# A change to a kernel

A Trainium2 kernel in raw Bass. Each change is traced through the code before it is run; then its result is given, and at the end why.

## The inputs

From the reference program:

~~~python
kernel_name = 'mk_xattn_ffn_d2_seqx_r8_b82d88'
~~~

The reference program's inputs, by name, type and shape:

~~~text
x: float32 [1, 1024, 128]
ctx_1024: float32 [1, 6404, 128]
L0_xattn_ln_m_g: float32 [128]
L0_xattn_ln_m_b: float32 [128]
L0_xattn_ln_l_g: float32 [128]
L0_xattn_ln_l_b: float32 [128]
L0_xattn_Wq: float32 [128, 1024]
L0_xattn_Wkv: float32 [128, 2048]
L0_xattn_Wout: float32 [1024, 128]
L0_ffn_controller: float32 [128, 32, 4]
L0_ffn_f1: float32 [128, 32, 4, 32]
L0_ffn_bias: float32 [32, 4, 32]
L0_ffn_f2: float32 [32, 4, 32, 128]
L1_xattn_w_cq: float32 [128]
L1_xattn_b_cq: float32 []
L1_xattn_w_c: float32 [128]
L1_xattn_b_c: float32 []
L1_xattn_w_q: float32 [128]
L1_xattn_b_q: float32 []
L1_xattn_W_l: float32 [128, 512]
L1_xattn_b_l: float32 [128]
L1_ffn_Wc: float32 [128, 32, 4]
L1_ffn_bc: float32 [32, 4]
L1_ffn_W1: float32 [32, 4, 128, 32]
L1_ffn_b1: float32 [32, 4, 32]
L1_ffn_W2: float32 [32, 4, 128, 32]
L1_ffn_b2: float32 [32, 4, 128]
~~~

## The kernel

This version passes the check below. Parts that the changes do not touch are left out, as marked.

~~~python
from contextlib import ExitStack
import concourse.bass as bass
from concourse import mybir
F32 = mybir.dt.float32
F16 = mybir.dt.float16
BF16 = mybir.dt.bfloat16
ALU = mybir.AluOpType
ACT = mybir.ActivationFunctionType
AX = mybir.AxisListType
P = 128
TOKENS, CONTEXT, D = 1024, 6404, 128
TOKEN_TILES = TOKENS // P
CTX_TILES = CONTEXT // P
CTX_ROWS = CTX_TILES * P
TAIL = CONTEXT - CTX_ROWS
EPS = 1e-5
HEADS, DH = 16, 64
KEYS = CONTEXT + TOKENS
# ... lines 19 to 22 left out
BANK = 512
K_CHUNKS = -(-KEYS // BANK)
# ... lines 25 to 31 left out
REST_COL = MAX_CHUNKS * 2 * BANK
# ... lines 33 to 41 left out
class Steps:
    def __init__(self, engine, sem):
        self.engine, self.sem, self.count = engine, sem, 0
# ... lines 45 to 47 left out
    def link(self, instruction):
        self.done(instruction)
        self.engine.wait_ge(self.sem, self.count)
# ... lines 51 to 55 left out
    def sb(self, name, shape, dtype=F32):
        return self.enter_context(self.nc.sbuf_tensor(f"{self.name}_{name}", shape, dtype))
# ... lines 58 to 79 left out
def norm_moments(dve, steps, ns, lo, hi, n=P):
    st = ns.stats
    a, b, var, mean = (t[0:n, lo:hi] for t in (ns.a, ns.b, ns.var, ns.mean))
    steps.done(dve.tensor_tensor(a, st[0:n, lo:hi, 1], st[0:n, lo:hi, 4], op=ALU.add))
    steps.done(dve.tensor_tensor(b, st[0:n, lo:hi, 1], st[0:n, lo:hi, 4], op=ALU.subtract))
    steps.link(dve.tensor_tensor(var, st[0:n, lo:hi, 2], st[0:n, lo:hi, 5], op=ALU.add))
    steps.done(dve.tensor_scalar(mean, a, 0.5, None, ALU.mult))
    steps.done(dve.tensor_scalar(var, var, 1.0 / D, EPS, ALU.mult, ALU.add))
    steps.link(dve.tensor_tensor(b, b, b, op=ALU.mult))
    dve.scalar_tensor_tensor(var, b, 0.25, var, ALU.mult, ALU.add).then_inc(ns.var_ready, 1)
def norm_rstd(dve, steps, ns, lo, hi, turn, n=P):
    var, std, r, a = (t[0:n, lo:hi] for t in (ns.var, ns.std, ns.rstd, ns.a))
    dve.wait_ge(ns.std_ready, turn)
    steps.link(dve.reciprocal(r, std))
    steps.link(dve.tensor_tensor(a, r, r, op=ALU.mult))
    steps.link(dve.tensor_tensor(a, a, var, op=ALU.mult))
    steps.link(dve.tensor_scalar(a, a, -0.5, 1.5, ALU.mult, ALU.add))
    steps.link(dve.tensor_tensor(r, r, a, op=ALU.mult))
def norm_sqrt(act, ns, lo, hi, turn, n=P):
    act.wait_ge(ns.var_ready, turn)
    act.activation(ns.std[0:n, lo:hi], ns.var[0:n, lo:hi], ACT.Sqrt).then_inc(ns.std_ready, 1)
def normalize(dve, out, in_, ns, t, n=P):
    return dve.tensor_scalar(out, in_, ns.mean[0:n, t:t + 1], ns.rstd[0:n, t:t + 1], ALU.subtract, ALU.mult)
# ... lines 103 to 108 left out
def stage_prepare(nc, pers, A):
    sc = Scope(nc, "prep", pers.whole)
    with sc:
        ctx = sc.sb("ctx", [P, CTX_TILES, D])
        tail = sc.sb("tail", [TAIL, D])
        lat = sc.sb("lat", [P, TOKEN_TILES, D])
# ... lines 115 to 118 left out
        full = sc.sb("full", [P, NF, BANK])
# ... lines 120 to 132 left out
        X, kvh, kvl, ident = pers.X, pers.kvh, pers.kvl, pers.ident
        def tiles_of(c):
            return [t for t in range(4 * c, min(4 * c + 4, KEY_TILES))]
        def width(c):
            return min(BANK, KEYS - c * BANK)
        block = sc.enter_context(nc.Block())
        @block.sync
        def _(sp):
            sp.dma_start(X[:, :, :], A["x"][0].rearrange("(t p) d -> p t d", p=P)).then_inc(x_in, 16)
# ... lines 142 to 145 left out
            sp.dma_start(tail[:, :], A["ctx"][0, CTX_ROWS:CONTEXT, :]).then_inc(tail_in, 16)
        @block.scalar
        def _(act):
# ... lines 149 to 158 left out
            for r in range(2):
                act.activation(pers.wk_h[:, :, r, :], wkv[:, 0:1024].rearrange("p (h d) -> p h d", d=DH), ACT.Copy)\
                   .then_inc(w_high, 1)
                act.activation(pers.wq_h[:, :, r, :], wq[:, :].rearrange("p (h d) -> p h d", d=DH), ACT.Copy)\
                   .then_inc(w_high, 1)
            act.activation(pers.wv_h[:, :], wkv[:, 1024:2048], ACT.Copy).then_inc(w_high, 1)
            act.wait_ge(g_in, 64)
            for c in range(K_CHUNKS):
# ... lines 167 to 169 left out
                w = width(c)
# ... lines 171 to 179 left out
                for o0, o1, kind in parts:
                    g, b = gains[:, kind:kind + 1], gains[:, kind + 1:kind + 2]
                    last = act.activation(full[:, c % NF, o0:o1], T[c % NF][:, o0:o1], ACT.Identity, bias=b, scale=g)
                    if o1 == w:
                        last.then_inc(full_ready, 1)
                    last = act.activation(kvh[:, c * BANK + o0:c * BANK + o1], T[c % NF][:, o0:o1], ACT.Identity,
                                          bias=b, scale=g)
# ... lines 187 to 195 left out
        def _(dve):
            steps = Steps(dve, vec)
            dve.wait_ge(x_in, 16)
            for t in range(TOKEN_TILES):
                last = dve.bn_stats(nx.stats[:, t, :], X[:, t, :])
            steps.link(last)
            norm_moments(dve, steps, nx, 0, TOKEN_TILES)
            norm_rstd(dve, steps, nx, 0, TOKEN_TILES, 1)
            for t in range(TOKEN_TILES):
                last = normalize(dve, lat[:, t, :], X[:, t, :], nx, t)
            steps.link(last)
            for t in range(TOKEN_TILES):
                last = dve.bn_stats(nl.stats[:, t, :], lat[:, t, :])
            steps.link(last)
            norm_moments(dve, steps, nl, 0, TOKEN_TILES)
            norm_rstd(dve, steps, nl, 0, TOKEN_TILES, 1)
            for n in range(CL):
# ... lines 213 to 215 left out
                steps.link(last)
                norm_moments(dve, steps, nk, n * PER, (n + 1) * PER)
            dve.wait_ge(tail_in, 16)
            steps.link(dve.bn_stats(nk.stats[0:TAIL, CTX_TILES, :], tail[:, :]))
# ... lines 220 to 222 left out
            def low_parts(c):
                dve.wait_ge(full_ready, c + 1)
                dve.wait_ge(high_ready, c + 1)
                k = slice(c * BANK, c * BANK + width(c))
                dve.tensor_tensor(kvl[:, k], full[:, c % NF, 0:width(c)], kvh[:, k], op=ALU.subtract)\
# ... lines 228 to 261 left out
def stage_attention(nc, pers, A):
    sc = Scope(nc, "att", pers.whole)
    with sc:
# ... lines 265 to 271 left out
        scores16 = [sc.sb(f"scores16_{n}", [P, 2 * BANK], BF16) for n in range(2)]
        running = [sc.sb(f"running{n}", [P, 2 * BANK], BF16) for n in range(2)]
# ... lines 274 to 276 left out
        rden = sc.sb("rden", [P, TOKEN_TILES])
        zeros = sc.sb("zeros", [P, BANK], F16)
        warm = sc.sb("warm", [1, 1])
        S = [pers.banks[:, 2 * n:2 * n + 2, :].rearrange("p b q -> p (b q)") for n in range(2)]
        X = pers.banks[:, 4:6, :]
# ... lines 282 to 293 left out
        def kwidth(c):
            return min(BANK, KEYS - c * BANK)
        def bank(c):
            return S[c % 4 // 2][:, (c % 2) * BANK:(c % 2) * BANK + kwidth(c)]
        def group(g):
            return list(range(8 * g, min(8 * g + 8, KEY_TILES)))
        def projection_order(first):
            order = []
            for c in range(REST_STEPS):
                order += [("k", c)] + ([] if first else [("rest", c)])
            order += [("k", 4), ("k", 5)] + ([] if first else [("top", 0)])
# ... lines 305 to 310 left out
        def _(pe):
            def project_k(a, c, first):
                if c >= 4:
                    pe.wait_ge(k_split, a * K_CHUNKS + c - 3)
                elif not first:
                    pe.wait_ge(k_split, a * K_CHUNKS)
                    pe.wait_ge(exp_done, EXP0 + (a - 1) * KEY_TILES)
                r = kvh[:, c * BANK:c * BANK + kwidth(c)]
                rl = kvl[:, c * BANK:c * BANK + kwidth(c)]
# ... lines 320 to 324 left out
            def project_v(a, g):
# ... lines 326 to 331 left out
                for t in group(g):
                    n = TAIL if t == FULL_TILES else P
                    o = X[0:n, g % 2, (t % 8) * DH:(t % 8 + 1) * DH]
# ... lines 335 to 339 left out
            def project_q(a, i, first):
                if not first:
                    pe.wait_ge(top_placed, a)
                r = kvh[:, LATENT_COL + i * BANK:LATENT_COL + (i + 1) * BANK]
                rl = kvl[:, LATENT_COL + i * BANK:LATENT_COL + (i + 1) * BANK]
                wh = pers.wq_h[:, dyn(a), :, :].rearrange("p a r d -> p (a r d)")
                wl = pers.wq_l[:, dyn(a), :, :].rearrange("p a r d -> p (a r d)")
                pe.matmul(X[:, i, :], wh, r, start=True, stop=False)
                pe.matmul(X[:, i, :], wh, rl, start=False, stop=False)
                pe.matmul(X[:, i, :], wl, r, start=False, stop=True).then_inc(q_projected, 1)
            def project(a, first=False):
                for what, n in projection_order(first):
                    if what == "k":
                        project_k(a, n, first)
# ... lines 354 to 357 left out
                    elif what == "q":
                        project_q(a, n, first)
                    else:
                        project_v(a, n)
            def max_slot(m, j, c, slot, ready):
# ... lines 363 to 368 left out
                par = m % 2
                lhs = qc[:, dyn(par), dyn(j * P, P)].rearrange("p a q -> p (a q)")
                for i in range(2):
                    rhs = kc[:, dyn(par), (2 * c + i) * BANK:(2 * c + i + 1) * BANK].rearrange("p a q -> p (a q)")
                    last = pe.matmul(X[:, i, :], lhs, rhs, start=True, stop=True)
                last.then_inc(max_scored, 1)
            def rest_step(m, r):
# ... lines 376 to 379 left out
                par = m % 2
                for i in range(2):
                    j = 2 * r + i
                    lhs = qc[:, dyn(par), j * P:(j + 1) * P].rearrange("p a q -> p (a q)")
                    rhs = kc[:, dyn(par), REST_COL:KEYS].rearrange("p a q -> p (a q)")
                    last = pe.matmul(X[:, i, 0:REST], lhs, rhs, start=True, stop=True)
                last.then_inc(rest_scored, 1)
            def spread_top(m):
                pe.wait_ge(top_ready, m + 1)
                for j in range(TOKEN_TILES):
                    o = X[DH:P, j // 4, (j % 4) * P:(j % 4 + 1) * P]
                    last = pe.matmul(o, top[:, j:j + 1].to_broadcast([P, DH]), ident[:, :], start=True, stop=True)
                last.then_inc(top_spread, 1)
            def score(b, t, tile, after_projection):
                if after_projection is None:
                    pe.wait_ge(exp_done, EXP0 + b * KEY_TILES + tile - 1)
                elif after_projection:
                    pe.wait_ge(k_split, (b + 2) * K_CHUNKS)
                else:
                    pe.wait_ge(exp_done, EXP0 + b * KEY_TILES)
                par = b % 2
                st = S[t % 2]
                for lhs, rhs, start in ((kc, qc, True), (kd, qd, False)):
                    w = lhs[:, dyn(par), dyn(tile * P, P)].rearrange("p a q -> p (a q)")
                    for i in range(2):
                        r = rhs[:, dyn(par), i * BANK:(i + 1) * BANK].rearrange("p a q -> p (a q)")
                        last = pe.matmul(st[:, i * BANK:(i + 1) * BANK], w, r, start=start, stop=not start)
                last.then_inc(scored, 1)
            def wait_on_zeros():
                pe.matmul(O[:, 0, 0:DH], zeros[:, 0:P], zeros[:, 0:DH], start=False, stop=False, skip_group_check=True)
            def apply_high(b, t, tile, n=P):
                par = b % 2
                high = v[0:n, dyn(par), dyn(tile), 0:DH + 1].rearrange("p a t c -> p (a t c)")
                low = v[0:n, dyn(par), dyn(tile), DH + 1:VCOLS].rearrange("p a t c -> p (a t c)")
# ... lines 414 to 432 left out
            def attend(b, with_max):
# ... lines 434 to 439 left out
                score(b, 0, 0, with_max)
                score(b, 1, 1, with_max)
                def tile_step(t, tile, slot, ready):
# ... lines 443 to 446 left out
                    score(b, t, tile + 2, None)
# ... lines 448 to 452 left out
                for t in range(LOOP_TILES, KEY_TILES):
# ... lines 454 to 456 left out
                    if t + 2 < KEY_TILES:
                        score(b, t, t + 2, None)
            pe.wait_ge(constants, 5)
            project(0, first=True)
# ... lines 461 to 473 left out
        def _(act):
            def project(a, first=False):
                par = a % 2
                for what, n in projection_order(first):
                    if what == "k":
                        act.wait_ge(k_projected, a * K_CHUNKS + n + 1)
                        o = kc[:, dyn(par), n * BANK:n * BANK + kwidth(n)].rearrange("p a q -> p (a q)")
                        act.activation(o, bank(n), ACT.Copy).then_inc(k_high, 1)
                    elif what == "q":
                        act.wait_ge(q_projected, a * 2 + n + 1)
                        o = qc[:, dyn(par), n * BANK:(n + 1) * BANK].rearrange("p a q -> p (a q)")
                        act.activation(o, X[:, n, :], ACT.Copy).then_inc(q_high, 1)
                    elif what == "v":
# ... lines 487 to 489 left out
                        o = v[:, dyn(par), whole[0]:whole[0] + w, 0:DH].rearrange("p a t c -> p (a t) c")
                        last = act.activation(o, X[:, n % 2, 0:w * DH].rearrange("p (t c) -> p t c", c=DH), ACT.Copy)
                        if w < len(group(n)):
                            o = v[0:TAIL, dyn(par), FULL_TILES, 0:DH].rearrange("p a c -> p (a c)")
                            last = act.activation(o, X[0:TAIL, n % 2, w * DH:(w + 1) * DH], ACT.Copy)
                        last.then_inc(v_high, 1)
            def copy_slot(m, j, half, c, slot):
# ... lines 497 to 503 left out
                act.activation(o[:, :], X[:, :, :].rearrange("p a q -> p (a q)"), ACT.Copy).then_inc(max_copied, 1)
            def exp(b, t, tile, n=P):
# ... lines 506 to 508 left out
                act.activation(prob[t % 2][0:n, :], S[t % 2][0:n, :], ACT.Exp, scale=SCALE).then_inc(exp_done, 1)
# ... lines 510 to 524 left out
            act.activation(warm[:, :], zeros[0:1, 0:1], ACT.Exp).then_inc(exp_done, 1)
            project(0, first=True)
# ... lines 527 to 536 left out
        def _(dve):
            def place_top(m):
                dve.wait_ge(top_spread, m + 1)
                o = qd[DH:P, dyn(m % 2), :].rearrange("p a q -> p (a q)")
                dve.tensor_scalar(o, X[DH:P, :, :].rearrange("p a q -> p (a q)"), -1.0, LIFT, ALU.mult, ALU.add)\
                   .then_inc(top_placed, 1)
            def split_k(a, c):
                par = a % 2
                dve.wait_ge(k_high, a * K_CHUNKS + c + 1)
                k = slice(c * BANK, c * BANK + kwidth(c))
                o = kd[0:DH, dyn(par), k].rearrange("p a q -> p (a q)")
                h = kc[0:DH, dyn(par), k].rearrange("p a q -> p (a q)")
                dve.tensor_tensor(o, bank(c)[0:DH, :], h, op=ALU.subtract).then_inc(k_split, 1)
            def split_v(a, g):
                par = a % 2
# ... lines 552 to 555 left out
                o = v[:, dyn(par), tt, DH + 1:VCOLS].rearrange("p a t c -> p (a t) c")
                h = v[:, dyn(par), tt, 0:DH].rearrange("p a t c -> p (a t) c")
                x = X[:, g % 2, 0:n * DH].rearrange("p (t c) -> p t c", c=DH)
                last = dve.tensor_tensor(o, x, h, op=ALU.subtract)
                if n < len(group(g)):
                    o = v[0:TAIL, dyn(par), FULL_TILES, DH + 1:VCOLS].rearrange("p a c -> p (a c)")
                    h = v[0:TAIL, dyn(par), FULL_TILES, 0:DH].rearrange("p a c -> p (a c)")
                    last = dve.tensor_tensor(o, X[0:TAIL, g % 2, n * DH:(n + 1) * DH], h, op=ALU.subtract)
                last.then_inc(v_split, 1)
            def split_q(a, i):
                par = a % 2
                dve.wait_ge(q_high, a * 2 + i + 1)
                k = slice(i * BANK, (i + 1) * BANK)
                top_half = qc[0:DH, dyn(par), k].rearrange("p a q -> p (a q)")
                low_half = qc[DH:P, dyn(par), k].rearrange("p a q -> p (a q)")
                dve.tensor_copy(qd[0:DH, dyn(par), k].rearrange("p a q -> p (a q)"), top_half).then_inc(q_split, 1)
                dve.tensor_tensor(low_half, X[DH:P, i, :], low_half, op=ALU.subtract).then_inc(q_split, 1)
            def project(a, first=False):
                for what, n in projection_order(first):
# ... lines 575 to 586 left out
            def take_slot(m, j, half, c, slot):
# ... lines 588 to 594 left out
                if c == MAX_CHUNKS - 1:
                    dve.wait_ge(max_taken, taken)
                    dve.tensor_tensor(r[:, 0:BANK], r[:, 0:BANK], r[:, BANK:2 * BANK], op=ALU.max)\
                       .then_inc(folded, 1)
                    dve.wait_ge(folded, m * TOKEN_TILES + j + 1)
                    dve.tensor_reduce(loop_max[:, dyn(j)], r[:, 0:BANK], axis=AX.X, op=ALU.max)\
                       .then_inc(max_reduced, 1)
            def rest_step(m, r):
                dve.wait_ge(rest_scored, m * REST_STEPS + r + 1)
                dve.tensor_reduce(rest_max[:, 2 * r:2 * r + 2], X[:, :, 0:REST], axis=AX.X, op=ALU.max)\
# ... lines 605 to 620 left out
            def attend(b, with_max):
# ... lines 622 to 637 left out
                r = rden[:, :].rearrange("p (b j) -> p b j", b=2)
                dve.reciprocal(r, sums[:, :, :, DH]).then_inc(inverted, 1)
                dve.wait_ge(inverted, b + 1)
                for i in range(2):
                    o = att[:, 4 * i:4 * i + 4, dyn(b * DH, DH)]
                    last = dve.tensor_tensor(o, sums[:, i, :, 0:DH], spread_columns(rden[:, 4 * i:4 * i + 4], DH),
                                             op=ALU.mult)
# ... lines 645 to 656 left out
            project(0, first=True)
# ... lines 658 to 670 left out
def stage_attention_out(nc, pers, A):
    sc = Scope(nc, "wout", pers.whole)
    KT = HEADS * DH // P
    with sc:
        wout = sc.sb("w", [P, KT, D])
        att_t = [sc.sb(f"att_t{n}", [P, KT, P]) for n in range(2)]
        T = [pers.banks[:, 2 * n:2 * n + 2, :].rearrange("p b (k q) -> p (b k) q", q=P) for n in range(2)]
        Y = [pers.banks[:, 4 + n, 0:D] for n in range(2)]
        w_in, transposed, front_copied, back_copied, multiplied, added = (
            sc.sem(n) for n in ("w_in", "transposed", "front_copied", "back_copied", "multiplied", "added"))
        X, att, ident = pers.X, pers.att, pers.ident
# ... lines 682 to 687 left out
            def transpose(j):
                if j >= 2:
                    pe.wait_ge(front_copied, j - 1)
                    pe.wait_ge(back_copied, j - 1)
                for k in range(KT):
                    last = pe.transpose(T[j % 2][:, k, :], att[:, j, k * P:(k + 1) * P], ident[:, :])
                last.then_inc(transposed, 1)
# ... lines 695 to 714 left out
        def _(act):
            for j in range(TOKEN_TILES):
                o, i = copy(act, j, 0)
                act.activation(o, i, ACT.Copy).then_inc(front_copied, 1)
        @block.vector
        def _(dve):
            for j in range(TOKEN_TILES + 1):
# ... lines 722 to 724 left out
                if j >= 1:
                    dve.wait_ge(multiplied, j)
                    dve.tensor_tensor(X[:, j - 1, :], Y[(j - 1) % 2][:, :], X[:, j - 1, :], op=ALU.add)\
                       .then_inc(added, 1)
def stage_experts(nc, pers, A, name, layer, out=None):
    sc = Scope(nc, name, pers.whole)
    second = layer == 1
    W = P // GROUP
    with sc:
        n = sc.sb("n", [P, TOKEN_TILES, D])
# ... lines 735 to 737 left out
        down = sc.sb("down", [P, EXPERTS, D])
# ... lines 739 to 749 left out
        result = sc.sb("result", [P, GROUPS, D])
        if second:
            control_bias = sc.sb("control_bias", [P, 1])
            down_bias = sc.sb("down_bias", [P, D])
# ... lines 754 to 756 left out
        B = [pers.banks[:, i, :] for i in range(NB)]
        names = ("control_in up_in down_in bias_in tie_ready vec normalized transposed copied scored picked "
                 "pick_transposed pick_copied took took_copied up_done hidden_zeroed biased_ready hidden_front hidden_back bias_transposed "
                 "bias_copied down_transposed down_copied down_done down_read result_transposed result_copied "
                 "returned added stored").split()
        s = {x: sc.sem(x) for x in names}
        X, ident = pers.X, pers.ident
        block = sc.enter_context(nc.Block())
        @block.sync
        def _(sp):
# ... lines 767 to 773 left out
            if out is not None:
                view = out[0].rearrange("(t p) d -> p t d", p=P)
                for i in range(2):
                    sp.wait_ge(s["added"], i + 1)
                    sp.dma_start(view[:, 4 * i:4 * i + 4, :], X[:, 4 * i:4 * i + 4, :]).then_inc(s["stored"], 16)
                sp.wait_ge(s["stored"], 32)
# ... lines 780 to 786 left out
        def _(act):
# ... lines 788 to 795 left out
            for i in range(2):
                act.wait_ge(s["transposed"], i + 1)
                act.activation(n_t[:, i * BANK:(i + 1) * BANK], B[i][:, :], ACT.Copy).then_inc(s["copied"], 1)
            act.wait_ge(s["bias_transposed"], 1)
            act.activation(up_bias_t[:, :], B[6][:, 0:EXPERTS], ACT.Copy).then_inc(s["bias_copied"], 1)
            if second:
                for k in range(EXPERTS // W):
                    act.wait_ge(s["down_transposed"], k + 1)
                    act.activation(down[:, 4 * k:4 * k + 4, :], B[6 + k % 2][:, :].rearrange("p (e d) -> p e d", d=D),
                                   ACT.Copy).then_inc(s["down_copied"], 1)
            for i in range(2):
                act.wait_ge(s["pick_transposed"], i + 1)
                act.activation(pick[:, 4 * i:4 * i + 4, :], B[i][:, :].rearrange("p (t c) -> p t c", c=ES), ACT.Copy)\
# ... lines 809 to 815 left out
            for k in range(EXPERTS // W):
                act.wait_ge(s["down_done"], k + 1)
                act.activation(result_t[:, k * 4 * SETS:(k + 1) * 4 * SETS, :],
                               B[k % 4][:, :].rearrange("p (c g) -> p c g", g=GROUPS), ACT.Copy)\
                   .then_inc(s["down_read"], 1)
        @block.vector
        def _(dve):
            steps = Steps(dve, s["vec"])
            for t in range(TOKEN_TILES):
                last = dve.bn_stats(ns.stats[:, t, :], X[:, t, :])
            steps.link(last)
            norm_moments(dve, steps, ns, 0, TOKEN_TILES)
            norm_rstd(dve, steps, ns, 0, TOKEN_TILES, 1)
            for t in range(TOKEN_TILES):
                normalize(dve, n[:, t, :], X[:, t, :], ns, t).then_inc(s["normalized"], 1)
# ... lines 831 to 835 left out
            for i in range(2):
                dve.wait_ge(s["scored"], i + 1)
                g = slice(i * H, (i + 1) * H)
                bias = control_bias[:, 0:1] if second else 0.0
                steps.link(dve.scalar_tensor_tensor(logits[:, g, :], B[2 + i][:, :].rearrange("p (g t) -> p g t", t=GROUP),
                                                    bias, tied, ALU.add, ALU.add))
                steps.link(dve.tensor_reduce(largest[:, g], logits[:, g, :], axis=AX.X, op=ALU.max))
# ... lines 843 to 851 left out
            for i in range(2):
                dve.wait_ge(s["up_done"], i + 1)
                e = slice(i * EXPERTS // 2, (i + 1) * EXPERTS // 2)
                dve.tensor_tensor(biased[:, e, :], B[i][:, :].rearrange("p (e g) -> p e g", g=GROUPS),
                                  spread_columns(up_bias_t[:, e], GROUPS), op=ALU.add).then_inc(s["biased_ready"], 1)
# ... lines 857 to 862 left out
            for k in range(GROUPS // 4):
                dve.wait_ge(s["result_transposed"], k + 1)
                o = result[:, 4 * k:4 * k + 4, :]
                i_ = B[4 + k % 2][:, :].rearrange("p (g d) -> p g d", d=D)
                if second:
                    if k == 0:
                        dve.wait_ge(s["bias_in"], 32)
                    b = down_bias[:, :].rearrange("p (one d) -> p one d", one=1).to_broadcast([P, 4, D])
                    dve.tensor_tensor(o, i_, b, op=ALU.add).then_inc(s["result_copied"], 1)
                else:
                    dve.tensor_copy(o, i_).then_inc(s["result_copied"], 1)
            for i in range(2):
                dve.wait_ge(s["returned"], i + 1)
                x = X[:, 4 * i:4 * i + 4, :]
                dve.tensor_tensor(x, B[6 + i][:, :].rearrange("p (t d) -> p t d", d=D), x, op=ALU.add)\
                   .then_inc(s["added"], 1)
        @block.tensor
        def _(pe):
# ... lines 881 to 886 left out
            for i in range(2):
                pe.wait_ge(s["copied"], i + 1)
                pe.matmul(B[2 + i][:, :], control[:, :], n_t[:, i * BANK:(i + 1) * BANK], start=True, stop=True)\
# ... lines 890 to 915 left out
                        last = pe.matmul(B[2 + g][:, t * ES:(t + 1) * ES], n[r, j, :], pick[r, j, :], start=True,
                                         stop=True)
                    last.then_inc(s["took"], 1)
            pe.wait_ge(s["up_in"], 16)
            pe.wait_ge(s["took_copied"], 2 * W)
            for c in range(ES):
                e, q = c // SETS, c % SETS
                o = B[e // 16][q * ESIZE:(q + 1) * ESIZE, (e % 16) * GROUPS:(e % 16 + 1) * GROUPS]
                last = pe.matmul(o, up[:, c, :], taken_t[:, :, c], start=True, stop=True)
                if c % (ES // 2) == ES // 2 - 1:
                    last.then_inc(s["up_done"], 1)
            pe.wait_ge(s["hidden_front"], 1)
            pe.wait_ge(s["hidden_back"], 1)
            if second:
                pe.wait_ge(s["down_copied"], EXPERTS // W)
            else:
                pe.wait_ge(s["down_in"], 16)
            for k in range(EXPERTS // W):
                if k >= 4:
                    pe.wait_ge(s["down_read"], k - 3)
                for e in range(4):
                    last = pe.matmul(B[k % 4][:, e * P:(e + 1) * P], down[:, 4 * k + e, :],
                                     hidden[:, 4 * k + e, :, :].rearrange("p s g -> p (s g)"), start=True, stop=True)
                last.then_inc(s["down_done"], 1)
            pe.wait_ge(s["down_read"], EXPERTS // W)
            for k in range(GROUPS // 4 + 1):
                if k < GROUPS // 4:
                    if k >= 2:
                        pe.wait_ge(s["result_copied"], k - 1)
                    for i in range(4):
                        last = pe.transpose(B[4 + k % 2][:, i * P:(i + 1) * P], result_t[:, :, 4 * k + i], ident[:, :])
                    last.then_inc(s["result_transposed"], 1)
                if k >= 1:
                    j = k - 1
                    pe.wait_ge(s["result_copied"], k)
                    for i in range(W):
                        g = 4 * j + i
                        last = pe.matmul(B[6 + j // 4][i * GROUP:(i + 1) * GROUP, (j % 4) * D:(j % 4 + 1) * D],
                                         pick_t[:, g, :], result[:, g, :], start=True, stop=True)
                    if j % 4 == 3:
                        last.then_inc(s["returned"], 1)
def stage_cross(nc, pers, A):
# ... lines 958 to 963 stand in the diff
        ctx_h = sc.sb("ctx_h", [P, QT, D], F16)
        ctx_l = sc.sb("ctx_l", [P, QT, D], F16)
        q_h = sc.sb("q_h", [P, CONTEXT], F16)
        q_l = sc.sb("q_l", [P, CONTEXT], F16)
        c = sc.sb("c", [P, TOKEN_TILES, D])
        c_t = sc.sb("c_t", [P, TOKENS])
        m_t = sc.sb("m_t", [P, TOKENS])
        m_h = sc.sb("m_h", [P, TOKENS], F16)
        m_l = sc.sb("m_l", [P, TOKENS], F16)
        w = sc.sb("w", [P, 3])
        bs = sc.sb("bs", [P, 4])
        scores = sc.sb("scores", [P, 2, CONTEXT])
        NPT = 3
        pt_h = sc.sb("pt_h", [P, NPT, BANK], F16)
        pt_l = sc.sb("pt_l", [P, NPT, BANK], F16)
# ... lines 979 to 984 stand in the diff
        c2q_t = sc.sb("c2q_t", [P, TOKENS])
        mixed_t = sc.sb("mixed_t", [P, TOKENS])
        back_t = sc.sb("back_t", [P, TOKENS])
        wl = sc.sb("wl", [P, 4, P])
        wl_t = sc.sb("wl_t", [P, 4, P])
        bl = sc.sb("bl", [P, D])
        level = sc.sb("level", [P, TOKEN_TILES])
        level_max = sc.sb("level_max", [P, 1])
        all_max = sc.sb("all_max", [P, 1])
        neg_all_max = sc.sb("neg_all_max", [P, 1])
        row_max = sc.sb("row_max", [1, P])
        one_max = sc.sb("one_max", [1, 1])
        b_att = sc.sb("b_att", [P, TOKEN_TILES])
        ones = sc.sb("ones", [P, P])
        q2c = sc.sb("q2c", [P, 1])
        rsum = sc.sb("rsum", [P, 1])
        ns = NormState(sc, "ns", TOKEN_TILES)
        B = [pers.banks[:, i, :] for i in range(8)]
        names = ("ctx_in tail_in w_in bl_in vec normalized transposed copied m_ready m_high m_split q_transposed "
                 "q_high q_split rows_high rows_split scored stored max_ready exponents probs_t probs_high probs_split "
                 "applied applied_read ready_ones wl_transposed wl_copied level_done level_ready row_ready "
                 "row_taken one_ready spread spread_read weights_ready summed summed_read c2q_ready c2q_transposed "
                 "c2q_copied factors projected added").split()
        s = {x: sc.sem(x) for x in names}
        X, ident = pers.X, pers.ident
        block = sc.enter_context(nc.Block())
        def width(k):
            return min(BANK, CONTEXT - k * BANK)
        def tiles_of(k):
            return list(range(4 * k, min(4 * k + 4, QT)))
        def rows(t):
            return TAIL if t == CTX_TILES else P
        def spans(k):
            whole = len([t for t in tiles_of(k) if t < CTX_TILES])
            out = [(0, whole * P, P)] if whole else []
# ... lines 1020 to 1025 stand in the diff
            sp.dma_start(tail[:, :], A["ctx"][0, CTX_ROWS:CONTEXT, :]).then_inc(s["tail_in"], 16)
        @block.gpsimd
        def _(pool):
            pool.memset(ones[:, :], 1.0).then_inc(s["ready_ones"], 1)
        @block.scalar
        def _(act):
            for i, v in enumerate((A["w_cq"], A["w_q"], A["w_c"])):
                act.dma_start(w[:, i:i + 1], column(v)).then_inc(s["w_in"], 16)
            for i, v in enumerate((A["b_c"], A["b_q"], A["b_cq"])):
                act.dma_start(bs[:, i:i + 1], v.partition_broadcast(P)).then_inc(s["w_in"], 16)
            act.dma_start(wl[:, :, :], A["w_l"].rearrange("o (k i) -> o k i", k=4)).then_inc(s["w_in"], 16)
            act.dma_start(bl[:, :], A["b_l"].partition_broadcast(P)).then_inc(s["bl_in"], 16)
            norm_sqrt(act, ns, 0, TOKEN_TILES, 1)
            for i in range(2):
                act.wait_ge(s["transposed"], i + 1)
                act.activation(c_t[:, i * BANK:(i + 1) * BANK], B[i][:, :], ACT.Copy).then_inc(s["copied"], 1)
            act.wait_ge(s["m_ready"], 1)
            act.activation(m_h[:, :], m_t[:, :], ACT.Copy).then_inc(s["m_high"], 1)
            act.wait_ge(s["ctx_in"], 16)
            act.wait_ge(s["tail_in"], 16)
            act.activation(ctx_h[0:TAIL, CTX_TILES, :], tail[:, :], ACT.Copy).then_inc(s["rows_high"], 1)
            for k in range(QC):
                act.wait_ge(s["q_transposed"], k + 1)
                act.activation(q_h[:, k * BANK:k * BANK + width(k)], B[2 + k % 4][:, 0:width(k)], ACT.Copy)\
                   .then_inc(s["q_high"], 1)
                t = slice(4 * k, min(4 * k + 4, CTX_TILES))
# ... lines 1052 to 1065 stand in the diff
                    x = (i * QC + k) % NPT
# ... lines 1067 to 1074 stand in the diff
                act.wait_ge(s["c2q_transposed"], i + 1)
                act.activation(c2q_t[:, i * BANK:(i + 1) * BANK], B[i][:, :], ACT.Copy).then_inc(s["c2q_copied"], 1)
        @block.vector
        def _(dve):
            steps = Steps(dve, s["vec"])
            for t in range(TOKEN_TILES):
                last = dve.bn_stats(ns.stats[:, t, :], X[:, t, :])
            steps.link(last)
            norm_moments(dve, steps, ns, 0, TOKEN_TILES)
            norm_rstd(dve, steps, ns, 0, TOKEN_TILES, 1)
            for t in range(TOKEN_TILES):
                normalize(dve, c[:, t, :], X[:, t, :], ns, t).then_inc(s["normalized"], 1)
            dve.wait_ge(s["w_in"], 16 * 7)
            steps.done(dve.tensor_tensor(bs[:, 3:4], bs[:, 0:1], bs[:, 1:2], op=ALU.add))
            dve.wait_ge(steps.sem, steps.count)
            steps.link(dve.tensor_tensor(bs[:, 3:4], bs[:, 3:4], bs[:, 2:3], op=ALU.add))
            dve.wait_ge(s["copied"], 2)
            dve.tensor_scalar(m_t[:, :], c_t[:, :], w[:, 0:1], w[:, 1:2], ALU.mult, ALU.add).then_inc(s["m_ready"], 1)
            dve.wait_ge(s["m_high"], 1)
            dve.tensor_tensor(m_l[:, :], m_t[:, :], m_h[:, :], op=ALU.subtract).then_inc(s["m_split"], 1)
            dve.wait_ge(s["rows_high"], 1)
            dve.tensor_tensor(ctx_l[0:TAIL, CTX_TILES, :], tail[:, :], ctx_h[0:TAIL, CTX_TILES, :], op=ALU.subtract)\
               .then_inc(s["rows_split"], 1)
            for k in range(QC):
                dve.wait_ge(s["q_high"], k + 1)
                r = slice(k * BANK, k * BANK + width(k))
                dve.tensor_tensor(q_l[:, r], B[2 + k % 4][:, 0:width(k)], q_h[:, r], op=ALU.subtract)\
                   .then_inc(s["q_split"], 1)
                dve.wait_ge(s["rows_high"], k + 2)
                t = slice(4 * k, min(4 * k + 4, CTX_TILES))
                dve.tensor_tensor(ctx_l[:, t, :], ctx[:, t, :], ctx_h[:, t, :], op=ALU.subtract)\
# ... lines 1106 to 1112 stand in the diff
                    dve.wait_ge(s["probs_t"], (i - 1) * QC)
                dve.tensor_scalar(scores[:, i % 2, k * BANK:k * BANK + width(k)], B[x % 4][:, 0:width(k)], 0.0, None,
                                  ALU.add, ALU.max, accum_out=chunk_max[:, k:k + 1]).then_inc(s["stored"], 1)
            def tile_max(i):
                dve.wait_ge(s["stored"], (i + 1) * QC)
                steps.link(dve.tensor_reduce(top[:, i:i + 1], chunk_max[:, :], axis=AX.X, op=ALU.max))
                dve.tensor_scalar(neg_top[:, i:i + 1], top[:, i:i + 1], -1.0, None, ALU.mult).then_inc(s["max_ready"], 1)
            def split_chunk(i, k):
                x = i * QC + k
                dve.wait_ge(s["probs_high"], x + 1)
                for lo, hi, n in spans(k):
                    last = dve.tensor_tensor(pt_l[0:n, x % NPT, lo:hi], B[4 + x % 3][0:n, lo:hi],
                                             pt_h[0:n, x % NPT, lo:hi], op=ALU.subtract)
# ... lines 1126 to 1145 stand in the diff
            dve.tensor_reduce(one_max[:, :], B[4][0:1, 0:P], axis=AX.X, op=ALU.max).then_inc(s["one_ready"], 1)
            dve.wait_ge(s["spread"], 1)
            dve.tensor_scalar(neg_all_max[:, :], B[5][:, 0:1], -1.0, None, ALU.mult).then_inc(s["spread_read"], 1)
            dve.wait_ge(s["summed"], 1)
            steps.link(dve.reciprocal(rsum[:, :], B[4][:, 0:1]))
            steps.link(dve.tensor_scalar(q2c[:, :], B[5][:, 0:1], rsum[:, 0:1], None, ALU.mult))
            steps.done(dve.tensor_scalar(back_t[:, :], c_t[:, :], q2c[:, 0:1], None, ALU.mult))
            dve.wait_ge(s["c2q_copied"], 2)
            dve.tensor_tensor(mixed_t[:, :], c_t[:, :], c2q_t[:, :], op=ALU.mult).then_inc(s["factors"], 1)
            dve.wait_ge(s["bl_in"], 16)
            for i in range(2):
                for t in range(4 * i, 4 * i + 4):
                    last = dve.tensor_tensor(X[:, t, :], X[:, t, :], bl[:, :], op=ALU.add)
            steps.link(last)
            for i in range(2):
                dve.wait_ge(s["projected"], i + 1)
                x = X[:, 4 * i:4 * i + 4, :]
                dve.tensor_tensor(x, B[2 + i][:, :].rearrange("p (t d) -> p t d", d=D), x, op=ALU.add)\
                   .then_inc(s["added"], 1)
        @block.tensor
        def _(pe):
            for t in range(TOKEN_TILES):
                pe.wait_ge(s["normalized"], t + 1)
                last = pe.transpose(B[t // 4][:, (t % 4) * P:(t % 4 + 1) * P], c[:, t, :], ident[:, :])
                if t % 4 == 3:
                    last.then_inc(s["transposed"], 1)
            pe.wait_ge(s["w_in"], 16 * 7)
            for k in range(4):
                last = pe.transpose(B[6][:, k * P:(k + 1) * P], wl[:, k, :], ident[:, :])
            last.then_inc(s["wl_transposed"], 1)
            pe.wait_ge(s["copied"], 2)
            for t in range(TOKEN_TILES):
                last = pe.matmul(B[7][:, t:t + 1], c_t[:, t * P:(t + 1) * P], w[:, 2:3], start=True, stop=True)
            last.then_inc(s["level_done"], 1)
            pe.wait_ge(s["ctx_in"], 16)
            pe.wait_ge(s["tail_in"], 16)
            for k in range(QC):
                if k >= 4:
                    pe.wait_ge(s["q_split"], k - 3)
                for t in tiles_of(k):
                    n = rows(t)
                    src = ctx[:, t, :] if t < CTX_TILES else tail[:, :]
                    last = pe.transpose(B[2 + k % 4][:, (t % 4) * P:(t % 4) * P + n], src, ident[0:n, 0:n])
                last.then_inc(s["q_transposed"], 1)
            pe.wait_ge(s["m_split"], 1)
            pe.wait_ge(s["q_split"], QC)
            pe.wait_ge(s["rows_split"], QC + 1)
            pe.wait_ge(s["wl_copied"], 1)
            def score(i, k):
                x = i * QC + k
                if x >= 4:
                    pe.wait_ge(s["stored"], x - 3)
                ch, cl = (m[:, i * P:(i + 1) * P] for m in (m_h, m_l))
                r = slice(k * BANK, k * BANK + width(k))
                o = B[x % 4][:, 0:width(k)]
                pe.matmul(o, ch, q_h[:, r], start=True, stop=False)
                pe.matmul(o, ch, q_l[:, r], start=False, stop=False)
# ... lines 1203 to 1210 stand in the diff
                    n = rows(t)
                    last = pe.transpose(B[4 + x % 3][0:n, (t % 4) * P:(t % 4 + 1) * P],
                                        scores[:, i % 2, t * P:t * P + n], ident[:, :])
# ... lines 1214 to 1241 stand in the diff
            pe.wait_ge(s["one_ready"], 1)
            pe.matmul(B[5][:, 0:1], ones[0:1, :], one_max[:, :], start=True, stop=True).then_inc(s["spread"], 1)
            pe.wait_ge(s["applied_read"], TOKEN_TILES)
            for t in range(TOKEN_TILES):
                last = pe.transpose(B[t // 4][:, (t % 4) * P:(t % 4 + 1) * P], c2q[:, t, :], ident[:, :])
                if t % 4 == 3:
                    last.then_inc(s["c2q_transposed"], 1)
            pe.wait_ge(s["weights_ready"], 1)
            for t in range(TOKEN_TILES):
                pe.matmul(B[4][:, 0:1], ones[:, :], b_att[:, t:t + 1], start=t == 0, stop=t == TOKEN_TILES - 1)
            for t in range(TOKEN_TILES):
                last = pe.matmul(B[5][:, 0:1], c[:, t, :], b_att[:, t:t + 1], start=t == 0, stop=t == TOKEN_TILES - 1)
            last.then_inc(s["summed"], 1)
            pe.wait_ge(s["factors"], 1)
            for t in range(TOKEN_TILES):
                for n, part in enumerate((c_t, c2q_t, mixed_t, back_t)):
                    last = pe.matmul(B[2 + t // 4][:, (t % 4) * D:(t % 4 + 1) * D], part[:, t * P:(t + 1) * P],
                                     wl_t[:, n, :], start=n == 0, stop=n == 3)
                if t % 4 == 3:
                    last.then_inc(s["projected"], 1)
class Persistent:
    def __init__(self, sc):
        self.whole = sc
        self.X = sc.sb("X", [P, TOKEN_TILES, D])
        self.ident = sc.sb("ident", [P, P])
        self.banks = sc.ps("banks", [P, 8, BANK])
def for_attention(pers, sc):
    pers.kvh = sc.sb("kvh", [P, KEYS], F16)
    pers.kvl = sc.sb("kvl", [P, KEYS], F16)
    pers.wk_h = sc.sb("wk_h", [P, HEADS, 2, DH], F16)
    pers.wk_l = sc.sb("wk_l", [P, HEADS, 2, DH], F16)
    pers.wq_h = sc.sb("wq_h", [P, HEADS, 2, DH], F16)
    pers.wq_l = sc.sb("wq_l", [P, HEADS, 2, DH], F16)
    pers.wv_h = sc.sb("wv_h", [P, HEADS * DH], F16)
    pers.wv_l = sc.sb("wv_l", [P, HEADS * DH], F16)
    pers.att = sc.sb("att", [P, TOKEN_TILES, HEADS * DH])
def build(nc, a, out):
    attention = dict(x=a["x"], ctx=a["ctx_1024"], ln_m_g=a["L0_xattn_ln_m_g"], ln_m_b=a["L0_xattn_ln_m_b"],
                     ln_l_g=a["L0_xattn_ln_l_g"], ln_l_b=a["L0_xattn_ln_l_b"], wq=a["L0_xattn_Wq"],
                     wkv=a["L0_xattn_Wkv"], wout=a["L0_xattn_Wout"])
    experts0 = dict(control=a["L0_ffn_controller"], up=a["L0_ffn_f1"], up_bias=a["L0_ffn_bias"], down=a["L0_ffn_f2"])
    cross = dict(ctx=a["ctx_1024"], w_cq=a["L1_xattn_w_cq"], b_cq=a["L1_xattn_b_cq"], w_c=a["L1_xattn_w_c"],
# ... lines 1284 to 1304 left out
def kernel(**inputs):
# ... lines 1306 to 1317 left out
    out = nc.dram_tensor("out", (1, TOKENS, D), F32, kind="ExternalOutput").ap()
# ... lines 1319 to 1321 left out
~~~

## The check

Each version is built for the chip and then run in the instruction-level simulator with its race detector on. The run must end, and the outputs must be finite and agree with the reference within bounds. A version can fail by a data race, a semaphore race, a deadlock, NaN or inf, wrong values, a read of memory that it has not written, or a refusal by the build. The simulator fills memory that was never written with NaN and refuses most reads of bytes that still belong to an earlier tile.

## Change 1, to the kernel above

~~~diff
--- before.py
+++ after.py
@@ -958,6 +958,10 @@
     sc = Scope(nc, "cross", pers.whole)
     QT = CTX_TILES + 1
     QC = -(-CONTEXT // BANK)
+    PIECES = -(-QC // 2)
+    AHEAD = 3
+    SCORED_BY = QC - 1 - AHEAD
+    APPLY_LAG = 2
     with sc:
         ctx = sc.sb("ctx", [P, CTX_TILES, D])
         tail = sc.sb("tail", [TAIL, D])
@@ -979,6 +983,7 @@
         chunk_max = sc.sb("chunk_max", [P, QC])
         top = sc.sb("top", [P, TOKEN_TILES])
         neg_top = sc.sb("neg_top", [P, TOKEN_TILES])
+        den_parts = sc.sb("den_parts", [P, TOKEN_TILES, PIECES])
         den = sc.sb("den", [P, TOKEN_TILES])
         rden = sc.sb("rden", [P, TOKEN_TILES])
         c2q = sc.sb("c2q", [P, TOKEN_TILES, D])
@@ -1020,6 +1025,10 @@
             if CTX_TILES in tiles_of(k):
                 out.append((whole * P, (whole + 1) * P, TAIL))
             return out
+        def scored_in(k):
+            if k < AHEAD:
+                return [2 * k, 2 * k + 1]
+            return [k + AHEAD] if k <= SCORED_BY else []
         @block.sync
         def _(sp):
             sp.dma_start(ctx[:, :, :], A["ctx"][0, 0:CTX_ROWS, :].rearrange("(p t) d -> p t d", p=P)).then_inc(s["ctx_in"], 16)
@@ -1052,14 +1061,18 @@
                 act.activation(ctx_h[:, t, :], ctx[:, t, :], ACT.Copy).then_inc(s["rows_high"], 1)
             act.wait_ge(s["wl_transposed"], 1)
             act.activation(wl_t[:, :, :].rearrange("p k o -> p (k o)"), B[6][:, :], ACT.Copy).then_inc(s["wl_copied"], 1)
-            def exponents(i, par):
+            def exponents(i, p):
                 act.wait_ge(s["max_ready"], i + 1)
-                act.activation(scores[:, par, :], scores[:, par, :], ACT.Exp, bias=neg_top[:, i:i + 1],
-                               accum_out=den[:, i:i + 1]).then_inc(s["exponents"], 1)
+                x = scores[:, i % 2, 2 * p * BANK:min(2 * (p + 1) * BANK, CONTEXT)]
+                act.activation(x, x, ACT.Exp, bias=neg_top[:, i:i + 1], accum_out=den_parts[:, i, p:p + 1])\
+                   .then_inc(s["exponents"], 1)
+            exponents(0, 0)
             for i in range(TOKEN_TILES):
-                if i == 0:
-                    exponents(0, 0)
                 for k in range(QC):
+                    if k % 2 == 0 and k // 2 + 1 < PIECES:
+                        exponents(i, k // 2 + 1)
+                    if k == QC - 1 and i + 1 < TOKEN_TILES:
+                        exponents(i + 1, 0)
                     act.wait_ge(s["probs_t"], i * QC + k + 1)
                     if i * QC + k >= NPT:
                         act.wait_ge(s["applied"], i * QC + k - NPT + 1)
@@ -1067,8 +1080,6 @@
                     for lo, hi, n in spans(k):
                         last = act.activation(pt_h[0:n, x, lo:hi], B[4 + (i * QC + k) % 3][0:n, lo:hi], ACT.Copy)
                     last.then_inc(s["probs_high"], 1)
-                if i + 1 < TOKEN_TILES:
-                    exponents(i + 1, (i + 1) % 2)
             act.wait_ge(s["spread_read"], 1)
             act.activation(b_att[:, :], level[:, :], ACT.Exp, bias=neg_all_max[:, 0:1]).then_inc(s["weights_ready"], 1)
             for i in range(2):
@@ -1106,7 +1117,7 @@
                    .then_inc(s["rows_split"], 1)
             dve.wait_ge(s["level_done"], 1)
             steps.link(dve.tensor_scalar(level[:, :], B[7][:, 0:TOKEN_TILES], bs[:, 3:4], None, ALU.add))
-            def store_chunk(i, k, first):
+            def store_chunk(i, k):
                 x = i * QC + k
                 dve.wait_ge(s["scored"], x + 1)
                 if k == 0 and i >= 2:
@@ -1126,20 +1137,24 @@
                 last.then_inc(s["probs_split"], 1)
             def finish_tile(i):
                 dve.wait_ge(s["applied"], (i + 1) * QC)
+                steps.link(dve.tensor_reduce(den[:, i:i + 1], den_parts[:, i, :], axis=AX.X, op=ALU.add))
                 steps.link(dve.reciprocal(rden[:, i:i + 1], den[:, i:i + 1]))
-                dve.tensor_scalar(c2q[:, i, :], B[7][:, 0:D], rden[:, i:i + 1], None, ALU.mult)\
+                dve.tensor_scalar(c2q[:, i, :], B[7][:, (i % 2) * D:(i % 2 + 1) * D], rden[:, i:i + 1], None, ALU.mult)\
                    .then_inc(s["applied_read"], 1)
             for k in range(QC):
-                store_chunk(0, k, True)
+                store_chunk(0, k)
             tile_max(0)
             for i in range(TOKEN_TILES):
                 for k in range(QC):
                     if i + 1 < TOKEN_TILES:
-                        store_chunk(i + 1, k, False)
+                        for n in scored_in(k):
+                            store_chunk(i + 1, n)
+                        if k == SCORED_BY:
+                            tile_max(i + 1)
                     split_chunk(i, k)
-                if i + 1 < TOKEN_TILES:
-                    tile_max(i + 1)
-                finish_tile(i)
+                    if k == APPLY_LAG and i:
+                        finish_tile(i - 1)
+            finish_tile(TOKEN_TILES - 1)
             steps.link(dve.tensor_tensor(level[:, :], level[:, :], top[:, :], op=ALU.add))
             dve.tensor_reduce(level_max[:, :], level[:, :], axis=AX.X, op=ALU.max).then_inc(s["level_ready"], 1)
             dve.wait_ge(s["row_ready"], 1)
@@ -1203,8 +1218,8 @@
                 pe.matmul(o, cl, q_h[:, r], start=False, stop=True).then_inc(s["scored"], 1)
             def transpose(i, k):
                 x = i * QC + k
-                if k == 0:
-                    pe.wait_ge(s["exponents"], i + 1)
+                if k % 2 == 0:
+                    pe.wait_ge(s["exponents"], i * PIECES + k // 2 + 1)
                 if x >= 3:
                     pe.wait_ge(s["probs_split"], x - 2)
                 for t in tiles_of(k):
@@ -1214,28 +1229,29 @@
                 last.then_inc(s["probs_t"], 1)
             def apply(i, k):
                 x = i * QC + k
-                if k == 0 and i >= 1:
-                    pe.wait_ge(s["applied_read"], i)
+                if k == 0 and i >= 2:
+                    pe.wait_ge(s["applied_read"], i - 1)
                 pe.wait_ge(s["probs_split"], x + 1)
                 for t in tiles_of(k):
                     n = rows(t)
                     col = slice((t % 4) * P, (t % 4 + 1) * P)
                     ph, pl = pt_h[0:n, x % NPT, col], pt_l[0:n, x % NPT, col]
-                    o = B[7][:, 0:D]
+                    o = B[7][:, (i % 2) * D:(i % 2 + 1) * D]
                     pe.matmul(o, ph, ctx_h[0:n, t, :], start=t == 0, stop=False)
                     pe.matmul(o, ph, ctx_l[0:n, t, :], start=False, stop=False)
                     last = pe.matmul(o, pl, ctx_h[0:n, t, :], start=False, stop=t == CTX_TILES)
                 last.then_inc(s["applied"], 1)
             for k in range(QC):
                 score(0, k)
-            for i in range(TOKEN_TILES):
-                for k in range(QC + 1):
-                    if k < QC:
-                        if i + 1 < TOKEN_TILES:
-                            score(i + 1, k)
-                        transpose(i, k)
-                    if k >= 1:
-                        apply(i, k - 1)
+            for x in range(TOKEN_TILES * QC + APPLY_LAG):
+                i, k = divmod(x, QC)
+                if i + 1 < TOKEN_TILES:
+                    for n in scored_in(k):
+                        score(i + 1, n)
+                if i < TOKEN_TILES:
+                    transpose(i, k)
+                if x >= APPLY_LAG:
+                    apply(*divmod(x - APPLY_LAG, QC))
             pe.wait_ge(s["level_ready"], 1)
             pe.wait_ge(s["ready_ones"], 1)
             pe.transpose(B[4][0:1, 0:P], level_max[:, :], ident[:, :]).then_inc(s["row_ready"], 1)
~~~

### Trace

1. Hunks in order.
- Constants. With CONTEXT=6404: QC=13, PIECES=7, AHEAD=3, SCORED_BY=9, APPLY_LAG=2.
- New SBUF `den_parts` [128,8,7], 224 bytes a partition.
- `scored_in(k)`: score chunks of the next tile issued at step k.
- ACT `exponents(i,p)`: Exp over 1024-column pieces, accumulator into `den_parts`, 7 increments of `exponents` per tile, interleaved with the `pt_h` copies.
- The old tile-end `exponents` call and its `max_ready` wait are removed.
- `store_chunk` loses an unused argument.
- DVE: `finish_tile` sums `den_parts` and reads B[7] columns (i%2)*128; stores follow `scored_in`; `tile_max(i+1)` at k=9; `finish_tile(i-1)` at k=2.
- PE `transpose` waits on `exponents` per piece.
- PE `apply`: `applied_read` wait becomes i-1 for i>=2, output in B[7] columns from (i%2)*128; flat loop with lag 2.

2. `scored_in`: k=0 gives [0,1], 1 gives [2,3], 2 gives [4,5], k=3..9 give 6..12, k=10..12 nothing. All 13 chunks appear once, ascending, on both PE and DVE, so `scored`>=x+1 and `stored`>=x-3 keep their meaning. `tile_max(i+1)` at k=9 waits `stored`>=(i+2)*13, met after chunk 12 is stored just before it.

3. Pieces: p=0 covers 0:1024 (chunks 0,1), p=6 covers 6144:6404 (chunk 12). `transpose(i,k)` at even k waits i*7+k//2+1: i=0,k=0 gives 1; k=12 gives 7; i=7,k=12 gives 56. ACT issues (0,0), pieces 1..6 at k=0,2,..,10, and (i+1,0) at k=12; 56 increments in piece order. Odd chunks follow the even chunk's wait on PE. Every `den_parts[:, i, p]` is written once.

4. `den_parts` read: `finish_tile(i)` waits `applied`>=(i+1)*13. apply(i,12) waited `probs_split`, which waited `probs_high`, which waited `probs_t` of transpose(i,12), which waited `exponents`>=i*7+7. All seven columns are written before the reduce; `steps.link` orders `den` before the reciprocal.

5. Overwrite of `scores[:, i%2]`: `store_chunk(i,0)` for i>=2 waits `probs_t`>=(i-1)*13, all transposes of tile i-2. `exponents(i+1,0)` waits `max_ready`>=i+2, posted after every store of that tile. `chunk_max` is rewritten after the linked reduce in `tile_max`. These hold.

6. Deadlock? At step x=13 (i=1,k=0) PE issues score(2,0), score(2,1), transpose(1,0), apply(0,11). score(2,0) needs `stored`>=23, reached during tile 0. Store (2,0) needs `probs_t`>=13, issued at x=12. At x=14, score(2,3) (index 29) needs `stored`>=26. At x=15, scores 30 and 31 need 27 and 28, stores DVE makes at (1,0) after split(0,12), which needs only transposes and copies already issued. ACT copy x needs `applied`>=x-2, apply(x-3), issued at PE step x-1. ACT's `exponents(i+1,0)` at k=12 needs DVE step (i,9), which needs split(i,8), earlier. DVE `finish_tile(0)` at (1,2) needs `applied`>=13; apply(0,12) is at PE step 14. apply(2,0), at x=28, needs `applied_read`>=1, long posted. The tail steps 104, 105 only apply (7,11), (7,12). No cycle appears.

7. `pt_l` slot x%3 and B[4+x%3]: transpose(x) waits `probs_split`>=x-2, releasing the bank from x-3; split(x) follows `probs_high`, behind ACT's `applied` wait. Both remain ordered.

8. Bank 7. PE's `apply(i,k)` writes `B[7][:, (i % 2) * D:...]`; DVE's `finish_tile` reads the other 128-column slice of the same 512-column bank, on all 128 partitions. Before the change, apply(i,0) waited `applied_read`>=i, so DVE's read ended before PE wrote the bank again. Is the read of tile i-1 still ordered against tile i's matmuls? Take i=1. apply(1,0) is issued at x=15 with no `applied_read` wait (the condition is i>=2), only `probs_split`>=14. apply(1,1) at x=16 waits `probs_split`>=15, apply(1,2) at x=17 waits >=16. DVE runs split(1,2), raising `probs_split` to 16, then `finish_tile(0)`, whose only cross-engine wait is `applied`>=13. So the `tensor_scalar` reading B[7][:,0:128] has no edge to or from apply(1,0), apply(1,1), apply(1,2), which write B[7][:,128:256]. split(1,2)'s chain through ACT's copy x=15 reaches `applied`>=13 and transpose(1,2), which PE issues before apply(1,0). Nothing orders them.

9. The Trainium skill, "PSUM — Partial Sum Buffer", states that two engines accessing one bank and quadrant at once collide even on disjoint columns, raising an error and corrupting reads, and that guarding must be by bank. Transposes at x=15 precede apply(1,0) on PE, and apply(1,2) is released by the very split before the finish, so overlap in time is likely as well. The same pattern recurs for i=2..7: apply(i,0) waits for finish(i-2) only, while finish(i-1) runs beside it. This is an unordered bank conflict in every run.

10. Written-bits: apply(1,0) has `start=t == 0`, clearing bank 7's bits. That page says the clear touches bits, not data, and matmuls complete in program order; apply(0,12) at x=14 precedes it, so tile 0's sum is finished and its bytes survive. Values are untouched by this route.

11. First apply against DVE's `level` read of B[7][:,0:8]: that read is linked before the stores and splits that apply(0,0) waits on. Ordered. After the loop, `applied_read`>=8 precedes the `c2q` transposes; finish is called for 0..6 in the loop and 7 after, eight increments. The new reduce and accumulator operands are fp32 SBUF, legal for their engines.

12. Weighing: counts, deadlock, first writes and values all close. The one open fault is step 8: DVE reading bank 7 while PE matmuls write the other slice with no semaphore between them, first met at `finish_tile(0)`. Byte ranges are disjoint, so the outcome depends on the detector tracking PSUM by bank. The forecast is a data race on PSUM bank 7.

Verdict before the run: it fails with a data race (chance of passing: 22 in 100).

### Result

The version failed with a data race.

~~~text
PsumBankConflict: PSUM bank conflict (core 0): DVE READ(all_banks) and the earlier PE WRITE(all_banks) both use PSUM bank 7, partitions 0-31, and nothing orders them: the earlier instruction is PE instruction #33077 and engine DVE is only synchronized with PE instructions through #33037.
Prior Instruction I-9766 :  PE Matmult out=[dt.float32@all_banks_set+3712:[[4096, 128], [1, 128]]] in=[dt.float16@cross_ctx_l_set+1024:[[6528, 128], [1, 128]], dt.float16@cross_pt_h_set:[[1536, 128], [1, 128]]] start_tensor_calc=False stop_tensor_calc=False tile_size=(128, 128) tile_position=(0, 0) 
Current Instruction I-8818 : DVE TensorScalarPtr wait:S[cross_vec]>=19 out=[dt.float32@cross_c2q_set:[[1024, 128], [1, 128]]] in=[dt.float32@all_banks_set+3584:[[4096, 128], [1, 128]], dt.float32@cross_rden_set:[[8, 128], [1, 1]]] op0=AluOpType.mult reverse0=False op1=AluOpType.bypass reverse1=False apply_transpose=False is_tensor_scalar_addr=False is_scalar_tensor_tensor=False is_tensor_tensor_scan=False negate_second_output=False  update:S[cross_applied_read]++1
~~~

## Trying a fix

Step 8 found it. `finish_tile(0)` reads offset 3584, bank 7's first 128 columns, while `apply(1,2)` (3712, `ctx_l` tile 8, `pt_h` slot 0) writes the next 128. The bank must be handed over whole: `apply(i,0)` waits for `applied_read` i, since no other bank is free.

~~~diff
--- before.py
+++ after.py
@@ -1230,6 +1230,6 @@
             def apply(i, k):
                 x = i * QC + k
-                if k == 0 and i >= 2:
-                    pe.wait_ge(s["applied_read"], i - 1)
+                if k == 0 and i >= 1:
+                    pe.wait_ge(s["applied_read"], i)
                 pe.wait_ge(s["probs_split"], x + 1)
                 for t in tiles_of(k):
~~~

Each read of bank 7 now lies between apply(i-1,12) and apply(i,0). The risk is deadlock: DVE reaches finish_tile(i-1) after split(i,2), which needs transpose(i,2) and `applied`>=13i. PE issues that transpose, and the scores for DVE's earlier stores, before apply(i,0) at step 13i+2; apply(i-1,12) is at 13i+1. No cycle closes. A second fault hidden behind the first remains possible but looks unlikely. Chance of passing: 90 in 100.

The patched version passed the check.

The pass confirms that the restored wait orders bank 7 and closes no deadlock cycle; the patched version was not run on a chip. It cures the fault without excess order, but gives up overlapping `finish_tile(i-1)` with `apply(i,0)`, so the alternating slices gain no overlap. "Each read" in the forecast is too wide: the `level` read precedes apply(0,0), and no apply follows `finish_tile(7)`.

## Why change 1 failed

Two engines that use one PSUM bank in the same 32-partition quadrant need an order between them, even on disjoint columns. The Trainium skill, "PSUM — Partial Sum Buffer", gives the rule, with status 1004 and mostly wrong reads, so a run on a chip would report that error and could read wrong values when they overlap (not run). Before the change, `pe.wait_ge(s["applied_read"], i)` for i >= 1 kept each tile's matmuls behind the previous tile's read.

The trace in hindsight. The forecast before the first run was right, and step 8 decided it. The result settles step 12's doubt, "depends on the detector tracking PSUM by bank": the check works per bank, and the message names partitions 0-31. That run stopped at this conflict, so steps 2 to 7 draw their support from the patched version, which keeps their waits and counts except one: in step 6, apply(2,0) now needs `applied_read` >= 2 instead of 1. Step 10 is tested by neither run, because in the patched version a tile's sum has been read before the next tile's `start` clears the bank's bits; it rests on that page's rule that the clear touches bits, not data. Step 1 reads as if the `max_ready` wait were gone; it stays in `exponents`, whose first call for the next tile moves to k=12, as steps 3 and 5 have it. No second fault showed.

To carry over. When a change double-buffers a PSUM accumulator and loosens the wait so that TensorE writes one buffer while another engine reads the other, compute the bank of each buffer: two column ranges of one bank in the same 32-partition quadrant still need an order between the two engines' accesses, by a semaphore or a chain of waits.
